# A change to a kernel

A Trainium2 kernel in Tile for eight cores. Each change is traced through the code before it is run; then its result is given, and at the end why.

## The inputs

From the reference program:

~~~python
kernel_name = 'mk_prb_d1_jaxref_r8_f38f38'
_drawn_inputs = setup_float32
def setup_float32(seed: int=0):
    np.random.seed(seed)
    _w = jnp.asarray
    def _L0_attn_setup():
        import jax, jax.numpy as jnp
        import numpy as np
        B, L, D, H = (4, 512, 256, 16)
        HD = D // H
        EPS = 1e-09
        def phi(x):
            return jax.nn.elu(x) + 1.0
        key = jax.random.key(0)
        k1, k2, k3 = jax.random.split(key, 3)
        x = jax.random.normal(k1, (B, L, D), dtype=jnp.float32)
        W_qkv = jax.random.normal(k2, (3 * D, D), dtype=jnp.float32) * D ** (-0.5)
        W_out = jax.random.normal(k3, (D, D), dtype=jnp.float32) * D ** (-0.5)
        return {'x': x, 'W_qkv': W_qkv, 'W_out': W_out}
    _L0_attn_in = _L0_attn_setup()
    def _L0_ffn_setup():
        import jax, jax.numpy as jnp
        import numpy as np
        HID = 256
        E = 8
        TOP_K = 2
        F = 176
        FS = 352
        SCALE = 2.5
        key = jax.random.key(0)
        ks = jax.random.split(key, 8)
        s = 0.02
        return {'hidden_states': jax.random.normal(ks[0], (1, 256, HID), jnp.float32), 'w_router': jax.random.normal(ks[1], (HID, E), jnp.float32) * s, 'w_gate': jax.random.normal(ks[2], (E, HID, F), jnp.float32) * s, 'w_up': jax.random.normal(ks[3], (E, HID, F), jnp.float32) * s, 'w_down': jax.random.normal(ks[4], (E, F, HID), jnp.float32) * s, 'ws_gate': jax.random.normal(ks[5], (HID, FS), jnp.float32) * s, 'ws_up': jax.random.normal(ks[6], (HID, FS), jnp.float32) * s, 'ws_down': jax.random.normal(ks[7], (FS, HID), jnp.float32) * s}
    _L0_ffn_in = _L0_ffn_setup()
    _d = {'L0_attn_x': _L0_attn_in['x'], 'L0_attn_W_qkv': _L0_attn_in['W_qkv'], 'L0_attn_W_out': _L0_attn_in['W_out'], 'L0_ffn_w_router': _L0_ffn_in['w_router'], 'L0_ffn_w_gate': _L0_ffn_in['w_gate'], 'L0_ffn_w_up': _L0_ffn_in['w_up'], 'L0_ffn_w_down': _L0_ffn_in['w_down'], 'L0_ffn_ws_gate': _L0_ffn_in['ws_gate'], 'L0_ffn_ws_up': _L0_ffn_in['ws_up'], 'L0_ffn_ws_down': _L0_ffn_in['ws_down']}
    _x0 = _d['L0_attn_x']
    _d['L0_attn_x'] = jax.random.normal(jax.random.fold_in(jax.random.key(0), 1), (4, 512, 256), dtype=_x0.dtype)
    del _x0
    return _d
def setup_float32(seed=0):
    import zlib
    import numpy as np
    out = dict(_drawn_inputs(seed))
    spreads = {}
    factors = {'L0_ffn_ws_gate': 2.882,
     'L0_ffn_ws_up': 2.852,
     'L0_ffn_ws_down': 2.846,
     'L0_ffn_w_router': 8.432}
    for name, (base, spread) in spreads.items():
        noise = np.random.default_rng([zlib.crc32(name.encode()), seed]).standard_normal(out[name].shape)
        drawn = base * np.exp(spread * noise) if base else spread * noise
        out[name] = jnp.asarray(drawn.astype(out[name].dtype))
    for name, factor in factors.items():
        out[name] = (out[name] * factor).astype(out[name].dtype)
    return out
def setup_inputs():
    return {k: jnp.asarray(v).astype(jnp.bfloat16) for k, v in setup_float32(0).items()}
~~~

## The kernel

This version passes the check below.

~~~python
import concourse.bass as bass
import concourse.tile as tile
from concourse import mybir
from concourse.libnrt import (
    PhysicalAddress,
    get_dma_mask_from_physical,
    logical_to_physical_core_id,
)
from concourse.masks import make_identity
BF = mybir.dt.bfloat16
F32 = mybir.dt.float32
ACT = mybir.ActivationFunctionType
ALU = mybir.AluOpType
GROUPS = [list(range(8))]
ORDER = """
plr k wqT lg lc123 q kE gs qE km mx v kf lc4 ex g6 T1 max kv ks dn g2 qm mr minea kvs qf ss g4 mineb rec s6
cbx rr gu s4 cexp g10 ss2 us s10 hs2 s2 g8 hs carry pc g0 s8 cb den u02 sg01 s0 pw u12 num T2 u01 sg11 sg00
u10 h01 D1hs woT sg10 u11 sg12 Ln sg02 u00 h12 Exp D0hs h02 D0h1 h00 ao0 D0h2 h11 ao1 D0h0 h10 D0ao D1h1 F0
D1ao D1h2 D1h0 D2hs D2h0 F1 D2h2 D2h1 D2ao F2
"""
BANK = {
    "xt0": 7, "xt1": 6, "wvt": 5, "wkt": 4, "xr": 3, "pwm": 2, "wqt": 0, "plr": 1, "k": 2, "q": 3, "gs": 4,
    "v": 5, "g6": 6, "ks": 7, "g2": 1, "kvs": 0, "g4": 2, "gu": 5, "g10": 3, "us": 4, "g8": 6, "pc": 2, "g0":
    3, "u02": 5, "pw": 1, "u12": 4, "u01": 2, "u10": 6, "acc1": 7, "u11": 3, "u00": 0, "acc0": 2, "acc2": 1,
}
ON_POOL = {"01", "10", "11", "ao0", "ao1"}
def input_shard_spec():
    every_core = ("core_a", "core_b", "hbm")
    return {
        "L0_attn_x": (("core_a", "core_b"), "hbm", None),
        "L0_ffn_w_gate": (every_core, None, None),
        "L0_ffn_w_up": (every_core, None, None),
    }
def kernel(tc: tile.TileContext, ins: dict, outs: list) -> None:
    nc = tc.nc
    x_d = ins["L0_attn_x"]
    out_d = outs[0]
    P, T, D = 128, 256, 256
    E, F, FS = 8, 176, 352
    NJ = E * F // P
    with (
        tc.sbuf_pool(name="const", bufs=1) as cp,
        tc.sbuf_pool(name="work", bufs=1) as wp,
        tc.psum_pool(name="banks", bufs=1) as pp,
        tc.manual_schedule(),
    ):
        def sb(name, shape, dt=F32):
            return wp.tile(shape, dt, name=name)
        ps_tiles = {}
        def psum(name, shape, dt=F32):
            if name not in ps_tiles:
                ps_tiles[name] = pp.tile(shape, dt, name="p_" + name, tag=f"bank{BANK[name]}")
            return ps_tiles[name]
        x_sb = sb("x_sb", [P, 2, D], BF)
        wk_sb = sb("wk_sb", [P, 2, D], BF)
        wv_sb = sb("wv_sb", [P, 2, D], BF)
        wq_sb = sb("wq_sb", [P, 2, D], BF)
        wo_sb = sb("wo_sb", [P, 2, D], BF)
        wr_sb = sb("wr_sb", [P, 2, E], BF)
        wsg_sb = sb("wsg_sb", [P, 2, FS], BF)
        wsu_sb = sb("wsu_sb", [P, 2, FS], BF)
        wsd_sb = sb("wsd_sb", [P, 3, D], BF)
        wg_sb = sb("wg_sb", [P, 2, E, F], BF)
        wu_sb = sb("wu_sb", [P, 2, E, F], BF)
        wd_sb = sb("wd_sb", [P, NJ, D], BF)
        wg1_sb = sb("wg1_sb", [P, 2, F], BF)
        wu1_sb = sb("wu1_sb", [P, 2, F], BF)
        dma = nc.sync.dma_start
        wqkv_v = ins["L0_attn_W_qkv"][:, :].rearrange("(o p) d -> p o d", p=P)
        pid = nc.scalar.partition_id()
        dma(out=x_sb[:, 0, :], in_=x_d[0, 0:P, :])
        nc.scalar.dma_start(out=wv_sb[:], in_=wqkv_v[:, 4:6, :])
        dma(out=x_sb[:, 1, :], in_=x_d[0, P:T, :])
        nc.scalar.dma_start(out=wq_sb[:], in_=wqkv_v[:, 0:2, :])
        dma(out=wk_sb[:], in_=wqkv_v[:, 2:4, :])
        dma(out=wg1_sb[:], in_=ins["L0_ffn_w_gate"][:, :, :].rearrange("e (p k) f -> p (e k) f", k=2))
        dma(out=wr_sb[:], in_=ins["L0_ffn_w_router"][:, :].rearrange("(p k) e -> p k e", k=2))
        dma(out=wu1_sb[:], in_=ins["L0_ffn_w_up"][:, :, :].rearrange("e (p k) f -> p (e k) f", k=2))
        dma(out=wsg_sb[:], in_=ins["L0_ffn_ws_gate"][:, :].rearrange("(p k) f -> p k f", k=2))
        dma(out=wsu_sb[:], in_=ins["L0_ffn_ws_up"][:, :].rearrange("(p k) f -> p k f", k=2))
        nc.scalar.preload_act_table_set("natural_log_exp_and_others")
        warm = sb("warm", [P, 512], BF)
        nc.vector.memset(warm[:], 0.0)
        ident = sb("ident", [P, P], BF)
        make_identity(nc, ident[:])
        ones = sb("ones", [P, P], BF)
        nc.gpsimd.memset(ones[:], 1.0)
        upper = sb("upper", [P, T], BF)
        nc.gpsimd.memset(upper[:], 1.0)
        nc.gpsimd.affine_select(
            upper[:], upper[:], pattern=[[1, T]], compare_op=ALU.is_ge, fill=0.0, base=0, channel_multiplier=-1
        )
        eps9 = sb("eps9", [P, 1])
        nc.vector.memset(eps9[:], 1e-9)
        eps5 = sb("eps5", [P, 1])
        nc.vector.memset(eps5[:], 1e-5)
        every = sb("every", [P, 9, 4])
        nc.gpsimd.memset(every[:, 0, :], 0.0)
        pieces = ((0, 0, D), (1, 0, P), (1, P, D))
        stage = [sb(f"stage{n}", [P, d1 - d0], BF) for n, (t, d0, d1) in enumerate(pieces)]
        gath = [sb(f"gath{t}", [P, 8, D], BF) for t in range(2)]
        cc_cm = tc.collective(
            replica_groups=GROUPS,
            shared_outs=[every[:, 1:9, :], gath[0][:], gath[1][:], wg_sb[:], wu_sb[:]],
            sems=8,
        )
        cc = cc_cm.__enter__()
        pwm = psum("pwm", [P, 512])
        for _ in range(4):
            nc.tensor.matmul(pwm[:], warm[:, 0:P], warm[:], start=True, stop=True)
        def fill():
            nc.tensor.matmul(pwm[:, 0:T], warm[:, 0:P], warm[:, 0:T], start=True, stop=True)
        fill()
        for n, (dst, src) in enumerate(((wg_sb, wg1_sb), (wu_sb, wu1_sb))):
            inc = cc.remote_dma_broadcast_einops(
                dst[:], src[:], remote_sem=cc.sems[n], repeat="R p k f -> S p k R f"
            )
            cc.wait_inc(cc.sems[n], inc, acquire=[dst[:]])
        dma(out=wo_sb[:], in_=ins["L0_attn_W_out"][:, :].rearrange("(o p) d -> p o d", p=P))
        dma(out=wsd_sb[:, 0:2, :], in_=ins["L0_ffn_ws_down"][0:256, :].rearrange("(o p) d -> p o d", p=P))
        dma(out=wsd_sb[0:96, 2, :], in_=ins["L0_ffn_ws_down"][256:352, :])
        dma(out=wd_sb[:], in_=ins["L0_ffn_w_down"][:, :, :].flatten_outer_dims().rearrange("(p j) d -> p j d", j=NJ))
        def wtrans(w, name):
            pt = psum(name, [P, 2, 2, P], BF)
            for k in range(2):
                for o in range(2):
                    nc.tensor.transpose(pt[:, k, o, :], w[:, o, k::2], ident[:])
            return pt
        xn = sb("xn", [P, 2, D], BF)
        xrT = sb("xrT", [P, 2, T], BF)
        xT = sb("xT", [P, 2, T], BF)
        wkT = sb("wkT", [P, 2, 2, P], BF)
        wvT = sb("wvT", [P, 2, 2, P], BF)
        wqT = sb("wqT", [P, 2, 2, P], BF)
        st = sb("st", [P, 2, 6])
        mv = sb("mv", [P, 2, 2])
        rstd = sb("rstd", [P, 2])
        pxr = psum("xr", [P, 2, T], BF)
        for t in range(2):
            for k in range(2):
                nc.tensor.transpose(pxr[:, k, t * P : (t + 1) * P], x_sb[:, t, k::2], ident[:])
        for t in range(2):
            nc.vector.bn_stats(st[:, t, :], x_sb[:, t, :])
        for t in range(2):
            nc.vector.bn_aggr(mv[:, t, :], st[:, t, :])
        nc.scalar.activation(rstd[:], mv[:, :, 1], ACT.Ln, bias=eps5[:])
        nc.scalar.activation(rstd[:], rstd[:], ACT.Exp, scale=-0.5)
        nc.scalar.copy(xrT[:], pxr[:])
        pv = wtrans(wv_sb, "wvt")
        pk = wtrans(wk_sb, "wkt")
        fill()
        nc.scalar.copy(wvT[:], pv[:])
        for t in range(2):
            nc.vector.tensor_scalar(
                xn[:, t, :], x_sb[:, t, :], mv[:, t, 0:1], rstd[:, t : t + 1], op0=ALU.subtract, op1=ALU.mult
            )
            px = psum(f"xt{t}", [P, 2, P], BF)
            for k in range(2):
                nc.tensor.transpose(px[:, k, :], xn[:, t, k::2], ident[:])
        nc.vector.tensor_copy(wkT[:], pk[:])
        for t in range(2):
            nc.vector.tensor_copy(xT[:, :, t * P : (t + 1) * P], ps_tiles[f"xt{t}"][:])
        wtrans(wq_sb, "wqt")
        ke, kr, qe, qr = (sb(n, [P, 2, D], BF) for n in ("ke", "kr", "qe", "qr"))
        kf = sb("kf", [P, 2, D], BF)
        kv = sb("kv", [P, 2, D], BF)
        qf = sb("qf", [P, 2, T])
        mine = sb("mine", [P, 4])
        carry = sb("carry", [P, 4])
        lg = sb("lg", [P, 3, E])
        lc = sb("lc", [P, 2, E])
        mx = sb("mx", [P, 2])
        ex = sb("ex", [P, 2, E])
        m8 = sb("m8", [P, 2, 8])
        dn = sb("dn", [P, 2])
        rr = sb("rr", [P, 2, E])
        cexp = sb("cexp", [P, 2, E, 16], BF)
        cb = sb("cb", [P, T], BF)
        ss = sb("ss", [P, 3, T], BF)
        hs = sb("hs", [P, 3, T], BF)
        s = sb("s", [P, NJ, T], BF)
        sg = sb("sg", [P, NJ, T], BF)
        h = sb("h", [P, NJ, T], BF)
        den = sb("den", [P, 2, T])
        num = sb("num", [P, 2, T])
        rden = sb("rden", [P, 2, T])
        ao = sb("ao", [P, 2, T], BF)
        woT = sb("woT", [P, 2, D], BF)
        idx = nc.scalar.snap((pid % 2) * pid)
        wgv = wg_sb[:].rearrange("p k e (q j) -> p k (e q) j", j=NJ)
        wuv = wu_sb[:].rearrange("p k e (q j) -> p k (e q) j", j=NJ)
        tok = [slice(0, P), slice(P, T)]
        wide = lambda ap: ap.unsqueeze(2).to_broadcast([P, 2, E])
        groups = ((0, 4), (4, 8), (8, 11))
        steps = {}
        def step(f):
            steps[f.__name__[3:]] = f
            return f
        def mm(out, lhsT, rhs, first, last):
            nc.tensor.matmul(out, lhsT, rhs, start=first, stop=last)
        @step
        def do_plr():
            p = psum("plr", [P, 3, E])
            for t in range(2):
                for k in range(2):
                    mm(p[:, t, :], xrT[:, k, tok[t]], wr_sb[:, k, :], k == 0, k == 1)
            for k in range(2):
                mm(p[:, 2, :], ones[:], wr_sb[:, k, :], k == 0, k == 1)
        @step
        def do_wqT():
            nc.vector.tensor_copy(wqT[:], ps_tiles["wqt"][:])
        def proj_t(name, wT):
            p = psum(name, [P, 2, D])
            for t in range(2):
                for k in range(2):
                    mm(p[:, t, :], xT[:, k, tok[t]], wT[:, k, :, :].rearrange("p a b -> p (a b)"), k == 0, k == 1)
        @step
        def do_k():
            proj_t("k", wkT)
        @step
        def do_v():
            proj_t("v", wvT)
        @step
        def do_q():
            p = psum("q", [P, 2, T])
            for i in range(2):
                for k in range(2):
                    mm(p[:, i, :], wqT[:, k, i, :], xT[:, k, :], k == 0, k == 1)
        @step
        def do_kE():
            nc.scalar.activation(ke[:], ps_tiles["k"][:], ACT.Exp)
        @step
        def do_qE():
            nc.scalar.activation(qe[:], ps_tiles["q"][:], ACT.Exp)
        @step
        def do_km():
            nc.vector.tensor_scalar(kr[:], ke[:], 1.0, None, op0=ALU.min)
        @step
        def do_qm():
            nc.vector.tensor_scalar(qr[:], qe[:], 1.0, None, op0=ALU.min)
        @step
        def do_kf():
            nc.vector.scalar_tensor_tensor(kf[:], ps_tiles["k"][:], 1.0, kr[:], op0=ALU.add, op1=ALU.max)
        @step
        def do_qf():
            nc.vector.scalar_tensor_tensor(qf[:], ps_tiles["q"][:], 1.0, qr[:], op0=ALU.add, op1=ALU.max)
        @step
        def do_kv():
            nc.vector.tensor_tensor(kv[:], ps_tiles["v"][:], kf[:], op=ALU.mult)
        def running(name, src):
            p = psum(name, [P, 2, T])
            for i in range(2):
                f = slice(i * P, (i + 1) * P)
                mm(p[:, i, 0:P], src[:, 0, f], upper[:, 0:P], True, True)
                mm(p[:, i, P:T], src[:, 0, f], upper[:, P:T], True, False)
                mm(p[:, i, P:T], src[:, 1, f], upper[:, 0:P], False, True)
        @step
        def do_ks():
            running("ks", kf)
        @step
        def do_kvs():
            running("kvs", kv)
        @step
        def do_minea():
            nc.vector.tensor_copy(mine[:, 0:2], ps_tiles["ks"][:, :, T - 1])
        @step
        def do_mineb():
            nc.vector.tensor_copy(mine[:, 2:4], ps_tiles["kvs"][:, :, T - 1])
        @step
        def do_cbx():
            inc = cc.remote_dma_broadcast_einops(
                every[:, 1:9, :], mine[:], remote_sem=cc.sems[2], repeat="R p f -> S p R f"
            )
            cc.wait_inc(cc.sems[2], inc, acquire=[every[:, 1:9, :]])
        @step
        def do_carry():
            nc.scalar.copy(carry[:], every[:, bass.ds(idx, 1), :].rearrange("p a f -> p (a f)"))
        @step
        def do_lg():
            nc.scalar.copy(lg[:], ps_tiles["plr"][:])
        @step
        def do_lc123():
            nc.gpsimd.tensor_tensor(
                lc[:], lg[:, 2:3, :].to_broadcast([P, 2, E]), wide(mv[:, :, 0]), op=ALU.mult
            )
            nc.gpsimd.tensor_tensor(lc[:], lg[:, 0:2, :], lc[:], op=ALU.subtract)
            nc.gpsimd.tensor_tensor(lc[:], lc[:], wide(rstd[:]), op=ALU.mult)
        @step
        def do_mx():
            nc.vector.tensor_reduce(mx[:], lc[:], axis=mybir.AxisListType.X, op=ALU.max)
        @step
        def do_lc4():
            nc.gpsimd.tensor_tensor(lc[:], lc[:], wide(mx[:]), op=ALU.subtract)
        @step
        def do_ex():
            nc.scalar.activation(ex[:], lc[:], ACT.Exp)
        @step
        def do_max():
            for t in range(2):
                nc.vector.max(m8[:, t, :], ex[:, t, :])
        @step
        def do_dn():
            nc.gpsimd.tensor_tensor(dn[:], m8[:, :, 0], m8[:, :, 1], op=ALU.add)
            nc.gpsimd.tensor_scalar(dn[:], dn[:], 0.4, None, op0=ALU.mult)
            nc.gpsimd.memset(m8[:, :, 2:8], -1.0)
        @step
        def do_mr():
            for t in range(2):
                nc.vector.match_replace(rr[:, t, :], m8[:, t, :], ex[:, t, :], 0.0)
        @step
        def do_rec():
            nc.vector.reciprocal(dn[:], dn[:])
        @step
        def do_rr():
            nc.gpsimd.tensor_tensor(rr[:], ex[:], rr[:], op=ALU.subtract)
            nc.gpsimd.tensor_tensor(rr[:], rr[:], wide(dn[:]), op=ALU.mult)
        @step
        def do_cexp():
            nc.gpsimd.tensor_copy(cexp[:], rr[:].unsqueeze(3).to_broadcast([P, 2, E, 16]))
        @step
        def do_pc():
            p = psum("pc", [P, T], BF)
            for t in range(2):
                nc.tensor.transpose(p[:, tok[t]], cexp[:, t, :, :].rearrange("p a b -> p (a b)"), ident[:])
        @step
        def do_cb():
            nc.vector.tensor_copy(cb[:], ps_tiles["pc"][:])
        @step
        def do_T1():
            nc.scalar.preload_act_table_set("silu_and_others")
        @step
        def do_T2():
            nc.scalar.preload_act_table_set("natural_log_exp_and_others")
        def shared_mm(name, w):
            p = psum(name, [P, 2, T])
            for i in range(2):
                for k in range(2):
                    mm(p[:, i, :], w[:, k, i * P : (i + 1) * P], xT[:, k, :], k == 0, k == 1)
        @step
        def do_gs():
            shared_mm("gs", wsg_sb)
        @step
        def do_us():
            shared_mm("us", wsu_sb)
        @step
        def do_gu():
            p = psum("gu", [P, 2, T])
            for i, w in enumerate((wsg_sb, wsu_sb)):
                for k in range(2):
                    mm(p[:96, i, :], w[:, k, 256:352], xT[:, k, :], k == 0, k == 1)
        @step
        def do_ss():
            nc.scalar.activation(ss[:, 0:2, :], ps_tiles["gs"][:], ACT.Silu)
        @step
        def do_ss2():
            nc.scalar.activation(ss[:96, 2, :], ps_tiles["gu"][:96, 0, :], ACT.Silu)
        @step
        def do_hs():
            nc.vector.tensor_tensor(hs[:, 0:2, :], ps_tiles["us"][:], ss[:, 0:2, :], op=ALU.mult)
        @step
        def do_hs2():
            nc.vector.tensor_tensor(hs[:96, 2, :], ps_tiles["gu"][:96, 1, :], ss[:96, 2, :], op=ALU.mult)
        def gate(j):
            p = psum(f"g{j}", [P, 2, T])
            for i in range(min(2, NJ - j)):
                for k in range(2):
                    mm(p[:, i, :], wgv[:, k, :, j + i], xT[:, k, :], k == 0, k == 1)
        def silu(j):
            n = min(2, NJ - j)
            nc.scalar.activation(s[:, j : j + n, :], ps_tiles[f"g{j}"][:, :n, :], ACT.Silu)
        def weigh(t, g):
            a, b = groups[g]
            eng = nc.gpsimd if f"{t}{g}" in ON_POOL else nc.vector
            eng.tensor_tensor(
                sg[:, a:b, tok[t]], s[:, a:b, tok[t]], cb[:, tok[t]].unsqueeze(1).to_broadcast([P, b - a, P]),
                op=ALU.mult,
            )
        def up(t, g):
            a, b = groups[g]
            p = psum(f"u{t}{g}", [P, 4, P])
            for j in range(a, b):
                for k in range(2):
                    mm(p[:, j - a, :], wuv[:, k, :, j], xT[:, k, tok[t]], k == 0, k == 1)
        def hidden(t, g):
            a, b = groups[g]
            nc.vector.tensor_tensor(
                h[:, a:b, tok[t]], ps_tiles[f"u{t}{g}"][:, : b - a, :], sg[:, a:b, tok[t]], op=ALU.mult
            )
        @step
        def do_den():
            for i in range(2):
                nc.vector.scalar_tensor_tensor(
                    den[:, i, :], ps_tiles["ks"][:, i, :], carry[:, i : i + 1], qf[:, i, :], op0=ALU.add, op1=ALU.mult
                )
        @step
        def do_num():
            for i in range(2):
                nc.vector.scalar_tensor_tensor(
                    num[:, i, :], ps_tiles["kvs"][:, i, :], carry[:, 2 + i : 3 + i], qf[:, i, :], op0=ALU.add, op1=ALU.mult
                )
        @step
        def do_Ln():
            nc.scalar.activation(rden[:], den[:], ACT.Ln, bias=eps9[:])
        @step
        def do_Exp():
            nc.scalar.activation(rden[:], rden[:], ACT.Exp, scale=-1.0)
        def attend(t):
            eng = nc.gpsimd if f"ao{t}" in ON_POOL else nc.vector
            eng.tensor_tensor(ao[:, :, tok[t]], num[:, :, tok[t]], rden[:, :, tok[t]], op=ALU.mult)
        @step
        def do_pw():
            p = psum("pw", [P, 2, 2, P], BF)
            for k in range(2):
                for o in range(2):
                    nc.tensor.transpose(p[:, k, o, :], wo_sb[:, o, k * P : (k + 1) * P], ident[:])
        @step
        def do_woT():
            nc.scalar.mul(woT[:], ps_tiles["pw"][:].rearrange("p k o d -> p k (o d)"), 0.25)
        out_v = out_d[:, :, :].rearrange("b (r t p) d -> p t (b r) d", t=2, p=P)
        def down(n, what):
            t, d0, d1 = pieces[n]
            p = psum(f"acc{n}", [P, d1 - d0])
            if what == "hs":
                ab = [(hs[:, i, tok[t]], wsd_sb[:, i, :]) for i in range(2)]
                ab += [(hs[0:96, 2, tok[t]], wsd_sb[0:96, 2, :])]
            elif what == "ao":
                ab = [(ao[:, k, tok[t]], woT[:, k, :]) for k in range(2)]
            else:
                ab = [(h[:, j, tok[t]], wd_sb[:, j, :]) for j in range(*groups[int(what[1])])]
            for a, b in ab:
                todo = left[n]
                left[n] -= 1
                mm(p[:], a, b[:, d0:d1], todo == 5 + NJ, todo == 1)
        left = [5 + NJ] * len(pieces)
        def finish(n):
            t, d0, d1 = pieces[n]
            nc.vector.tensor_tensor(stage[n][:], ps_tiles[f"acc{n}"][:], x_sb[:, t, d0:d1], op=ALU.add)
            nc.scalar.copy(gath[t][:, 0, d0:d1], stage[n][:])
            arrived, sent = cc.sems[3 + n], cc.sems[7]
            for arm in tc.SwitchCoreId([mybir.EngineType.Pool, mybir.EngineType.SP], n=256):
                rank = arm.logical % 8
                here = arm.pa.phys
                phys = [
                    logical_to_physical_core_id(arm.logical - rank + r, arm.node_id_4, trn_type="TRN2")
                    for r in range(8)
                ]
                if rank == 0:
                    total = sum(bin(get_dma_mask_from_physical(p, here)).count("1") for p in phys[1:])
                    cc.wait_inc(arrived, total, acquire=[gath[t][:, 1:8, d0:d1]])
                    if d1 == D:
                        nc.sync.dma_start(out=out_v[:, t, :, :], in_=gath[t][:])
                else:
                    pa = PhysicalAddress.from_phys(phys[0])
                    mask = get_dma_mask_from_physical(here, phys[0])
                    cc.remote_dma(
                        out_ap=gath[t][:, rank, d0:d1],
                        in_ap=stage[n][:],
                        remote_sem=arrived,
                        local_sem=sent,
                        pid=pa.pnc,
                        routing_id=pa.rid,
                        dma_engine_mask=mask,
                    )
                    if n == len(pieces) - 1:
                        cc.wait_inc(
                            sent,
                            len(pieces) * bin(mask).count("1"),
                            acquire_for_writing=[a[:] for a in stage],
                            block_collective=True,
                        )
        for j in range(0, NJ, 2):
            steps[f"g{j}"] = lambda j=j: gate(j)
            steps[f"s{j}"] = lambda j=j: silu(j)
        for t in range(2):
            steps[f"ao{t}"] = lambda t=t: attend(t)
            for g in range(3):
                steps[f"u{t}{g}"] = lambda t=t, g=g: up(t, g)
                steps[f"sg{t}{g}"] = lambda t=t, g=g: weigh(t, g)
                steps[f"h{t}{g}"] = lambda t=t, g=g: hidden(t, g)
        for n in range(len(pieces)):
            steps[f"F{n}"] = lambda n=n: finish(n)
            for what in ("hs", "ao", "h0", "h1", "h2"):
                steps[f"D{n}{what}"] = lambda n=n, what=what: down(n, what)
        for name in ORDER.split():
            steps[name]()
        cc_cm.__exit__(None, None, None)
~~~

## The check

Each version is built for the chip and then run in the instruction-level simulator with its race detector on. The run must end, and the outputs must be finite and agree with the reference within bounds. A version can fail by a data race, a semaphore race, a deadlock, NaN or inf, wrong values, a read of memory that it has not written, or a refusal by the build. The simulator fills memory that was never written with NaN and refuses most reads of bytes that still belong to an earlier tile. Tile gives a tile its slot at its first write; tiles of one tag take their slots in the order in which the code first writes them, while other ready work may be reordered; a deadlock over slots is found when the kernel is built.

## Change 1, to the kernel above

~~~diff
--- before.py
+++ after.py
@@ -13,17 +13,17 @@
 ALU = mybir.AluOpType
 GROUPS = [list(range(8))]
 ORDER = """
-plr k wqT lg lc123 q kE gs qE km mx v kf lc4 ex g6 T1 max kv ks dn g2 qm mr minea kvs qf ss g4 mineb rec s6
-cbx rr gu s4 cexp g10 ss2 us s10 hs2 s2 g8 hs carry pc g0 s8 cb den u02 sg01 s0 pw u12 num T2 u01 sg11 sg00
-u10 h01 D1hs woT sg10 u11 sg12 Ln sg02 u00 h12 Exp D0hs h02 D0h1 h00 ao0 D0h2 h11 ao1 D0h0 h10 D0ao D1h1 F0
-D1ao D1h2 D1h0 D2hs D2h0 F1 D2h2 D2h1 D2ao F2
+k wqT plr q kE v lg km qE lc123 kf g4 g6 mx kv lc4 g10 ex g0 T1 max qm dn gu qf ks rec mr kvs s6 rr minea pw
+s0 mineb cexp gs cbx s10 pc ss2 g8 ss cb hs2 us s4 u02 carry sg11 s8 hs g2 woT den D0hs s2 sg01 D2hs D1hs num
+u01 T2 u00 sg00 sg02 h01 u11 Ln sg12 u12 h00 D0h1 h02 Exp sg10 D0h0 h12 D0h2 ao0 D1h2 ao1 h11 D0ao u10 F0 D1ao
+D2ao h10 D2h1 D2h2 D1h1 D2h0 D1h0 F2 F1
 """
 BANK = {
-    "xt0": 7, "xt1": 6, "wvt": 5, "wkt": 4, "xr": 3, "pwm": 2, "wqt": 0, "plr": 1, "k": 2, "q": 3, "gs": 4,
-    "v": 5, "g6": 6, "ks": 7, "g2": 1, "kvs": 0, "g4": 2, "gu": 5, "g10": 3, "us": 4, "g8": 6, "pc": 2, "g0":
-    3, "u02": 5, "pw": 1, "u12": 4, "u01": 2, "u10": 6, "acc1": 7, "u11": 3, "u00": 0, "acc0": 2, "acc2": 1,
+    "xt0": 7, "xt1": 6, "wvt": 5, "wkt": 4, "xr": 3, "pwm": 1, "wqt": 0, "k": 1, "plr": 2, "q": 3, "v": 4,
+    "g4": 5, "g6": 6, "g10": 7, "g0": 0, "gu": 2, "ks": 1, "kvs": 4, "pw": 3, "gs": 6, "pc": 0, "g8": 7, "us":
+    0, "u02": 6, "g2": 2, "acc0": 5, "acc2": 7, "acc1": 0, "u01": 3, "u00": 1, "u11": 2, "u12": 4, "u10": 3,
 }
-ON_POOL = {"01", "10", "11", "ao0", "ao1"}
+ON_POOL = {"01", "02", "10", "11", "12", "ao1"}
 def input_shard_spec():
     every_core = ("core_a", "core_b", "hbm")
     return {
@@ -67,18 +67,18 @@
         wu1_sb = sb("wu1_sb", [P, 2, F], BF)
         dma = nc.sync.dma_start
         wqkv_v = ins["L0_attn_W_qkv"][:, :].rearrange("(o p) d -> p o d", p=P)
+        nc.scalar.preload_act_table_set("natural_log_exp_and_others")
         pid = nc.scalar.partition_id()
         dma(out=x_sb[:, 0, :], in_=x_d[0, 0:P, :])
-        nc.scalar.dma_start(out=wv_sb[:], in_=wqkv_v[:, 4:6, :])
         dma(out=x_sb[:, 1, :], in_=x_d[0, P:T, :])
+        dma(out=wk_sb[:], in_=wqkv_v[:, 2:4, :])
+        dma(out=wv_sb[:], in_=wqkv_v[:, 4:6, :])
         nc.scalar.dma_start(out=wq_sb[:], in_=wqkv_v[:, 0:2, :])
-        dma(out=wk_sb[:], in_=wqkv_v[:, 2:4, :])
         dma(out=wg1_sb[:], in_=ins["L0_ffn_w_gate"][:, :, :].rearrange("e (p k) f -> p (e k) f", k=2))
         dma(out=wr_sb[:], in_=ins["L0_ffn_w_router"][:, :].rearrange("(p k) e -> p k e", k=2))
         dma(out=wu1_sb[:], in_=ins["L0_ffn_w_up"][:, :, :].rearrange("e (p k) f -> p (e k) f", k=2))
         dma(out=wsg_sb[:], in_=ins["L0_ffn_ws_gate"][:, :].rearrange("(p k) f -> p k f", k=2))
         dma(out=wsu_sb[:], in_=ins["L0_ffn_ws_up"][:, :].rearrange("(p k) f -> p k f", k=2))
-        nc.scalar.preload_act_table_set("natural_log_exp_and_others")
         warm = sb("warm", [P, 512], BF)
         nc.vector.memset(warm[:], 0.0)
         ident = sb("ident", [P, P], BF)
@@ -146,8 +146,8 @@
         nc.scalar.activation(rstd[:], mv[:, :, 1], ACT.Ln, bias=eps5[:])
         nc.scalar.activation(rstd[:], rstd[:], ACT.Exp, scale=-0.5)
         nc.scalar.copy(xrT[:], pxr[:])
+        pk = wtrans(wk_sb, "wkt")
         pv = wtrans(wv_sb, "wvt")
-        pk = wtrans(wk_sb, "wkt")
         fill()
         nc.scalar.copy(wvT[:], pv[:])
         for t in range(2):
@@ -432,11 +432,14 @@
                 left[n] -= 1
                 mm(p[:], a, b[:, d0:d1], todo == 5 + NJ, todo == 1)
         left = [5 + NJ] * len(pieces)
+        halves = (slice(0, 64), slice(64, P))
+        finished = []
         def finish(n):
             t, d0, d1 = pieces[n]
+            finished.append(t)
+            last_of_tile = finished.count(t) == sum(q[0] == t for q in pieces)
             nc.vector.tensor_tensor(stage[n][:], ps_tiles[f"acc{n}"][:], x_sb[:, t, d0:d1], op=ALU.add)
             nc.scalar.copy(gath[t][:, 0, d0:d1], stage[n][:])
-            arrived, sent = cc.sems[3 + n], cc.sems[7]
             for arm in tc.SwitchCoreId([mybir.EngineType.Pool, mybir.EngineType.SP], n=256):
                 rank = arm.logical % 8
                 here = arm.pa.phys
@@ -445,26 +448,30 @@
                     for r in range(8)
                 ]
                 if rank == 0:
-                    total = sum(bin(get_dma_mask_from_physical(p, here)).count("1") for p in phys[1:])
-                    cc.wait_inc(arrived, total, acquire=[gath[t][:, 1:8, d0:d1]])
-                    if d1 == D:
-                        nc.sync.dma_start(out=out_v[:, t, :, :], in_=gath[t][:])
+                    if last_of_tile:
+                        parts = sum(q[0] == t for q in pieces)
+                        total = sum(bin(get_dma_mask_from_physical(p, here)).count("1") for p in phys[1:])
+                        for half, rows in enumerate(halves):
+                            cc.wait_inc(cc.sems[3 + 2 * t + half], parts * total, acquire=[gath[t][rows, 1:8, :]])
+                        for rows in halves:
+                            nc.sync.dma_start(out=out_v[rows, t, :, :], in_=gath[t][rows, :, :])
                 else:
                     pa = PhysicalAddress.from_phys(phys[0])
                     mask = get_dma_mask_from_physical(here, phys[0])
-                    cc.remote_dma(
-                        out_ap=gath[t][:, rank, d0:d1],
-                        in_ap=stage[n][:],
-                        remote_sem=arrived,
-                        local_sem=sent,
-                        pid=pa.pnc,
-                        routing_id=pa.rid,
-                        dma_engine_mask=mask,
-                    )
-                    if n == len(pieces) - 1:
+                    for half, rows in enumerate(halves):
+                        cc.remote_dma(
+                            out_ap=gath[t][rows, rank, d0:d1],
+                            in_ap=stage[n][rows, :],
+                            remote_sem=cc.sems[3 + 2 * t + half],
+                            local_sem=cc.sems[7],
+                            pid=pa.pnc,
+                            routing_id=pa.rid,
+                            dma_engine_mask=mask,
+                        )
+                    if len(finished) == len(pieces):
                         cc.wait_inc(
-                            sent,
-                            len(pieces) * bin(mask).count("1"),
+                            cc.sems[7],
+                            2 * len(pieces) * bin(mask).count("1"),
                             acquire_for_writing=[a[:] for a in stage],
                             block_collective=True,
                         )
~~~

### Trace

1. Hunks in order.
   - ORDER is rewritten. BANK is remapped over tags bank0 to bank7. ON_POOL becomes 01, 02, 10, 11, 12, ao1.
   - The table preload moves before `partition_id()`. The `wv_sb` load moves to `nc.sync`, and the loads of `wk_sb`/`wv_sb` are reordered.
   - `wtrans(wk_sb)` now precedes `wtrans(wv_sb)`.
   - `finish` splits every remote DMA into two 64-partition halves. It uses `cc.sems[3 + 2*t + half]`, waits once per tile, stores in two DMAs, and doubles the count on `cc.sems[7]`.

2. Is each step still present once? The D steps number 15: D0 hs,h1,h0,h2,ao; D1 hs,h2,ao,h1,h0; D2 hs,ao,h1,h2,h0. The six g, six s, six u, six sg and six h are there, with ao0, ao1, F0, F2, F1 and all single steps. `left[n]` starts at 5 + 11 = 16, and each piece spends 3 + 2 + 4 + 4 + 3 = 16. `todo == 16` falls on the hs step, giving start. `todo == 1` falls in D0ao, D1h0 and D2h0, which come before F0, F1 and F2.

3. Does any step read before its writer? Attention front:
   - k, kE, km, kf; q, qE, qm, qf; v, then kv after kf; ks and kvs, then minea and mineb, then cbx, carry, den, num. All are in order.
   - Router: plr, lg, lc123, mx, lc4, ex, max, dn. dn writes -1 into `m8[:, :, 2:8]`; mr follows dn, and rec follows dn. Then rr, cexp, pc, cb.
   - rec now precedes mr. They share no buffer, since rec touches `dn` and mr touches `rr`, `m8`, `ex`.

4. Expert side. sg11 and sg01 need s indices 4..7. s6 and s4 both precede sg11, and cb does too. sg00 needs s0 and s2, both earlier. sg02 and sg12 need 8..10, from s8 and s10, where s10 has n = min(2, 1) = 1. Each h follows its u and sg: h01 after u01/sg01, h00 after u00/sg00, h02 after u02/sg02, h12 after u12/sg12, h11 after u11/sg11, h10 after u10/sg10. ao0 and ao1 follow Exp and num, and woT precedes D0ao.

5. PSUM slots: could a new tile be written before the old one's last read in code order? That could close a slot cycle.
   - bank0: wqt (read wqT), g0 (s0), pc (cb), us (hs), acc1 from D1hs. s0 precedes pc, cb precedes us, hs precedes D1hs.
   - bank1: pwm (last `fill()` before the steps), k (kE, kf), ks (minea, den), u00. kf precedes ks, den precedes u00.
   - bank2: plr (lg), gu (ss2, hs2), g2 (s2), u11. hs2 precedes g2, s2 precedes u11.
   - bank3: xr (`xrT` copy), q (qE, qf), pw (woT), u01 (h01), u10. qf precedes pw, woT precedes u01, h01 precedes u10.
   - bank4: wkt, v (kv), kvs (mineb, num), u12. kv precedes kvs, num precedes u12.
   - bank5: wvt, g4 (s4), acc0 from D0hs; s4 is earlier.
   - bank6: xt1, g6 (s6), gs (ss), u02. s6 precedes gs, ss precedes u02.
   - bank7: xt0, g10 (s10), g8 (s8), acc2 from D2hs. s10 precedes g8, s8 precedes D2hs.
   No overlap is found in any bank.

6. Do open accumulations share a bank? The Trainium skill's PSUM page says a first matmul clears written bits over its whole bank in the quadrants written. acc0, acc1 and acc2 sit in banks 5, 0 and 7, and nothing else is written there after their hs steps. Inside `gate`, `shared_mm` and `up`, each k pair closes before the next start, so clearing bits leaves the finished data alone.

7. Activation tables. After T1 come s6, s0, s10, ss2, ss, s4, s8, s2, and T2 follows s2. ex precedes T1; Ln and Exp follow T2. The moved first preload still precedes the rstd Ln. `copy` and `mul` between them belong to the cheap filler functions.

8. New Pool work: sg02 and sg12 read `s` and `cb` and write `sg`, all SBUF, so the ban on PSUM for that engine is kept. ao0 goes to the Vector engine with SBUF operands starting at partition 0.

9. DMA changes. `wv_sb` keeps its destination and source slice `wqkv_v[:, 4:6, :]`; only the issuing queue changes. Tile orders the transposes behind the load. The swap of pk and pv writes different banks, 4 and 5, and both names are bound before their copies.

10. Semaphore indices. t = 0 gives 3 and 4; t = 1 gives 5 and 6; 0, 1, 2 are the broadcasts and 7 is local. The highest is 7 with `sems=8`, and none is used for two purposes.

11. Run `finish` by hand. F0: `finished = [0]`, count 1 against 1 piece, so last_of_tile is true. Rank 0 waits for 1 * total on sems 3 and 4. Each of seven senders issues one half DMA per semaphore. F2: `[0, 1]`, count 1 against 2, so rank 0's arm issues nothing. F1: `[0, 1, 1]`, count 2, so rank 0 waits for 2 * total on 5 and 6. Senders incremented each with F2 and with F1, giving 2 * total exactly.

12. Can partial increments of F2 and F1 meet that wait early? DMA engines finish independently, so the sum mixes them. The wait demands every increment that will ever come to the semaphore, so no proper subset passes it. The t = 0 wait has one DMA per sender and also takes all of them.

13. Does a 64-row DMA still add `bin(mask).count("1")`? The mask is passed unchanged. The body of `remote_dma` is left out, so the count for 64 rows cannot be read. 64 divides evenly over 1, 2, 4, 8 or 16 engines, and nothing printed ties the increment to the row count.

14. Local side: six DMAs per nonzero rank against `2 * len(pieces) * popcount`, 2 * 3 = 6. The wait is emitted at `len(finished) == 3`, in F1, which is last in ORDER although n is 1 there. The old test `n == len(pieces) - 1` would have fired in F2; the new one does not.

15. Coverage of the stores. For t = 1 each half wait acquires `gath[1][rows, 1:8, :]`. Columns 0:128 come from piece 1 and 128:256 from piece 2. Slot 0 is written by `nc.scalar.copy` in F2 and F1, both earlier in code. The store `out_v[rows, t, :, :]` is [64, 8, 256], matching `gath[t][rows, :, :]`, and the four stores cover disjoint outputs.

16. Cross-core wait: rank 0's wait in F0 needs other cores' F0, which needs only broadcasts rank 0 issued before, cbx the last. After F0 no Pool compute step remains (h10 and the D steps use PE and Vector). No cycle forms.

17. Weighing: slots, data order, counts and semaphores all balance. The riskiest new access is the store of `gath[1]`, fed by two pieces on one semaphore; `parts * total` closes it. What remains open is the unseen split of a 64-row remote DMA. The forecast is that the version passes.

Verdict before the run: it passes the check (chance of passing: 86 in 100).

### Result

The version passed the check.

## Why change 1 passed

A near version deadlocked:

~~~text
concourse.bass_interp.DeadlockException: Deadlock detected!
 Core 5 deadlocked waiting for Sem106 (collective_5_88), sem=0 is_ge 160 in instruction I-9142
 Core 5 deadlocked waiting for Sem97 (barrier_Pool_Activation_PE_DVE_SP_release), sem=0 is_ge 1 in instruction I-6138
~~~

From that version to this one:

~~~diff
--- before.py
+++ after.py
@@ -434,6 +434,9 @@
         left = [5 + NJ] * len(pieces)
         halves = (slice(0, 64), slice(64, P))
+        finished = []
         def finish(n):
             t, d0, d1 = pieces[n]
+            finished.append(t)
+            last_of_tile = finished.count(t) == sum(q[0] == t for q in pieces)
             nc.vector.tensor_tensor(stage[n][:], ps_tiles[f"acc{n}"][:], x_sb[:, t, d0:d1], op=ALU.add)
             nc.scalar.copy(gath[t][:, 0, d0:d1], stage[n][:])
@@ -446,5 +449,5 @@
                 ]
                 if rank == 0:
-                    if d1 == D:
+                    if last_of_tile:
                         parts = sum(q[0] == t for q in pieces)
                         total = sum(bin(get_dma_mask_from_physical(p, here)).count("1") for p in phys[1:])
@@ -466,5 +469,5 @@
                             dma_engine_mask=mask,
                         )
-                    if n == len(pieces) - 1:
+                    if len(finished) == len(pieces):
                         cc.wait_inc(
                             cc.sems[7],
~~~

The riskiest place is the send-completion wait in `finish`. ORDER now ends "F2 F1", so the piece with `n == 2` is finished second.

In this version `if len(finished) == len(pieces):` is true only in F1, after all three pieces have sent two halves each. Those six DMAs meet `2 * len(pieces) * bin(mask).count("1")`.

The near version tested `n == len(pieces) - 1`, true in F2. Only four half sends had gone out there, but six were demanded. A wait with `block_collective=True` runs on Pool and holds this collective's later sends, so F1's two sends sat behind a count that needed them.

The message fits a stuck Pool on core 5, a sending core, with a barrier release still at 0. The printed count 160 cannot be that send wait, since 160 is not a multiple of 6. It is likely the end-of-kernel count on an arrival semaphore, padded to rank 0's total, so the message does not name the send wait itself.

The other replaced test, `if d1 == D:`, would also have put rank 0's tile-1 store in F2, before F1's copy into `gath[1][:, 0, 0:P]` in code order. `last_of_tile` puts it in F1. No run isolates that fault.

The trace in hindsight. The forecast was right. Step 14 decided it: it counted six sends and saw that the old test "would have fired in F2"; it did not spell out that the blocking wait would then hold F1's sends. Step 11 placed rank 0's tile-1 wait in F1.

One false statement, in step 1: the change "waits once per tile". The loop over `halves` declares two waits per tile, on `cc.sems[3 + 2 * t + half]`, as step 11 itself counts. Step 16 treats rank 0's `cc.wait_inc` as something that could hold the core; without `block_collective=True` it executes nothing, and only the stores and the end of the kernel wait for its count.

Step 13 rested on the unprinted body of `remote_dma`. The pass settles in the simulator that the 64-row halves meet the announced counts; the chip is not run.

To carry over. When a change reorders pieces, check that a blocking send wait keyed to a piece index still comes after the last send it counts, and that a store keyed to an index still follows the last write of its tile.
